# A change to a kernel

A Trainium2 kernel in raw Bass. Each change is traced through the code before it is run; then its result is given, and at the end why.

## The inputs

From the reference program:

~~~python
kernel_name = 'mk_conv_preact_d1_conv_nhwc384_r2_e948ff'
_drawn_inputs = setup_inputs
def setup_inputs(seed: int=0):
    np.random.seed(seed)
    _w = jnp.asarray
    def _rec_inputs():
        import jax
        import jax.numpy as jnp
        _gk = jax.random.key(seed)
        x = -9.26e-05 + 0.9999 * jax.random.normal(jax.random.fold_in(_gk, 1), (1, 128, 192, 192), jnp.float32)
        return x
    x = _rec_inputs()
    def _L0_conv_setup():
        import jax, jax.numpy as jnp
        import numpy as np
        N_HEAD = 12
        SCALING = 0.17677669529663687
        key = jax.random.key(seed)
        ks = jax.random.split(key, 6)
        B, R, C, E = (1, 128, 192, 192)
        s = 1.0 / np.sqrt(E)
        return {'x': jax.random.normal(ks[0], (B, R, C, E), dtype=jnp.float32), 'Wq': jax.random.normal(ks[1], (E, E), dtype=jnp.float32) * s, 'Wk': jax.random.normal(ks[2], (E, E), dtype=jnp.float32) * s, 'Wv': jax.random.normal(ks[3], (E, E), dtype=jnp.float32) * s, 'Wq_s': jax.random.normal(ks[4], (E, E), dtype=jnp.float32) * s, 'Wk_s': jax.random.normal(ks[5], (E, E), dtype=jnp.float32) * s, 'res_mask': jnp.ones((B, C), dtype=jnp.int32), 'seq_mask': jnp.ones((B, R), dtype=jnp.int32)}
    _L0_conv_all = _L0_conv_setup()
    _L0_conv_in = {k: v for k, v in _L0_conv_all.items() if k in ('Wq', 'Wk', 'Wv', 'Wq_s', 'Wk_s', 'res_mask', 'seq_mask')}
    del _L0_conv_all
    return {'x': x, 'L0_conv_Wq': _L0_conv_in['Wq'], 'L0_conv_Wk': _L0_conv_in['Wk'], 'L0_conv_Wv': _L0_conv_in['Wv'], 'L0_conv_Wq_s': _L0_conv_in['Wq_s'], 'L0_conv_Wk_s': _L0_conv_in['Wk_s'], 'L0_conv_res_mask': _L0_conv_in['res_mask'], 'L0_conv_seq_mask': _L0_conv_in['seq_mask']}
def setup_inputs(seed=0):
    import zlib
    import numpy as np
    out = dict(_drawn_inputs(seed))
    spreads = {}
    factors = {'L0_conv_Wq': 8.0, 'L0_conv_Wk': 8.0, 'L0_conv_Wq_s': 8.0, 'L0_conv_Wk_s': 8.0}
    for name, (base, spread) in spreads.items():
        noise = np.random.default_rng([zlib.crc32(name.encode()), seed]).standard_normal(out[name].shape)
        drawn = base * np.exp(spread * noise) if base else spread * noise
        out[name] = jnp.asarray(drawn.astype(out[name].dtype))
    for name, factor in factors.items():
        out[name] = (out[name] * factor).astype(out[name].dtype)
    return out
~~~

## The kernel

This version passes the check below. Parts that the changes do not touch are left out, as marked.

~~~python
import concourse.bass as bass
from concourse import mybir
from contextlib import ExitStack
fp32 = mybir.dt.float32
fp16 = mybir.dt.float16
int32 = mybir.dt.int32
ALU = mybir.AluOpType
ACT = mybir.ActivationFunctionType
AX = mybir.AxisListType
R, C, E, H = 128, 192, 192, 12
D = E // H
G, GC = 32, E // 32
P = 128
E1 = E - P
HALF = H // 2
EH = HALF * D
FMAX = 3.4028234663852886e38
EPS = 1e-5
U_SCALE = 0.125
SW_SCALE = 2.0
CI = 8
SI = (2, 4)
CW = (2 * EH + E, 2 * EH)
RI = 16
NRC = R // RI
NCH = C // CI
XC = 32
NXC = C // XC
WQ, WK, WV, WQS, WKS = range(5)
def row_column_attention(nc, x, wq, wk, wv, wqs, wks, res_mask, seq_mask, out):
    xs = x.rearrange("b r c e -> (b r) c e")
    outs = out.rearrange("b r c e -> (b r) c e")
    xt_dram = nc.dram_tensor("xt_scratch", [NCH // 2, P, 6 * CI * R], fp16, kind="Internal").ap()
    v0_dram = nc.dram_tensor("v0_scratch", [P, R, 2 * E], fp16, kind="Internal").ap()
    v1_dram = nc.dram_tensor("v1_scratch", [2, E1, R, E], fp16, kind="Internal").ap()
    ctx = ExitStack()
    with ctx:
        def sb(name, shape, dt=fp32):
            return ctx.enter_context(nc.sbuf_tensor(name, shape, dt))
        def sem(name):
            return ctx.enter_context(nc.semaphore(name))
        BIG = sb("BIG", [P, C * E])
        X = BIG[:, :]
        AR = C * E // 2
        QA = BIG[:, 0:AR].bitcast(fp16).rearrange("p (m s) -> p m s", s=2 * C)
        KA = BIG[:, AR:2 * AR].bitcast(fp16).rearrange("p (m s) -> p m s", s=2 * C)
        TT = [BIG[:, c * CI * E:(c + 1) * CI * E].bitcast(fp16).rearrange("p (s t n) -> p t s n", t=3, s=2)
              for c in range(NCH)]
        VN = 3 * RI * E // 2
# ... lines 50 to 53 left out
        XO = [BIG[:, AR + 2 * k * RI * E:AR + 2 * (k + 1) * RI * E].rearrange("p (t r e) -> p t r e", t=2, e=E)
              for k in range(3)]
        EXTRA = sb("EXTRA", [P, 10496])
        place = [0]
        def part(n):
            place[0] += n
            return EXTRA[:, place[0] - n:place[0]]
        UH0, UL0, UH1, UL1 = (part(C * H // 2).bitcast(fp16) for _ in range(4))
        after_u = place[0]
        XN = [part(CI * E).rearrange("p (t n) -> p t n", t=3) for _ in range(3)]
        place[0] = after_u
        W = part(5 * 2 * E).rearrange("p (w t n) -> p w t n", w=5, t=2)
        ST = part(G * NXC * 6).rearrange("p (g c s) -> p g c s", g=G, c=NXC)
        WKT = part(2 * 256).rearrange("p (t n) -> p t n", t=2)
        QM = part(4 * C).rearrange("p (t a n) -> p t a n", t=2, a=2)
        X0 = part(2 * E).rearrange("p (t n) -> p t n", t=2)
        QX = part(2 * C).rearrange("p (t n) -> p t n", t=2)
        AB = part(2 * 256).rearrange("p (t n) -> p t n", t=2)
        row_i = part(C).bitcast(int32)
        place[0] = 0
        XT = [part(3 * CI * R // 2).bitcast(fp16) for _ in range(2)]
        at_first = place[0]
        VS = [part(CI * E).bitcast(fp16).rearrange("p (i s) -> p i s", s=2 * E) for _ in range(2)]
        at_tq = place[0]
        TQ = [[part(4 * EH) for _ in range(4)]]
        TQ = [[q[:, 0:SI[h] * EH].rearrange("p (m i) -> p m i", i=SI[h]) for q in TQ[0]] for h in range(2)]
        FLAT = part(C * H)
        AT = [EXTRA[:, o:o + HALF * 2 * C].bitcast(fp16).rearrange("p (h t n) -> p h t n", h=HALF, t=2)
              for o in (at_first, 0)]
        place[0] = at_tq
        LG = [part(2 * 256).rearrange("p (t n) -> p t n", t=2) for _ in range(2)]
        LLOW = [part(C) for _ in range(2)]
        OLOW = [EXTRA[:, at_tq + k * 512:at_tq + (k + 1) * 512] for k in range(3)]
        SW = sb("SW", [P, C * H])
        DM = SW[:, 0:G * 2 * NXC].rearrange("p (g k) -> p g k", g=G)
        WP = sb("WP", [P, 2, 2, sum(CW)], fp16)
        ident = sb("ident", [P, P])
        ones = sb("ones", [P, P])
        M01 = sb("M01", [P, 2, C])
        NEG = sb("NEG", [P, 2, C])
        small = sb("small", [P, 512])
        sp = [0]
        def col(n):
            sp[0] += n
            return small[:, sp[0] - n:sp[0]]
# ... lines 99 to 102 left out
        parity = col(2)
        mx5, m5t, mxb, rv5, d5 = col(5), col(1), col(5), col(5), col(5)
        alpha = col(1)
        s1, mean, s2, s3, var, y, t_n, y2 = (col(G) for _ in range(8))
        abc = col(6)
# ... lines 108 to 110 left out
        PS = ctx.enter_context(nc.psum_tensor("PS", [P, 8, 512], fp32))
        s_x = [sem(f"x_loaded{c}") for c in range(NXC)]
        s_params = sem("params_loaded")
        STORES = 16 * 7
        N_PARAMS = 5 * 3 + 2 + 4
        s_zero = sem("tiles_zeroed")
        s_const = sem("constants_ready")
        s_dve = sem("vector_step")
# ... lines 119 to 122 left out
        s_wsc = sem("weights_scaled")
        s_wh = sem("weight_highs_ready")
        s_wl = sem("weight_lows_ready")
        s_wkt = sem("wks_and_x0_transposed")
# ... lines 127 to 133 left out
        s_abT = sem("scale_shift_columns_psum")
        s_x0n = sem("x0_normalised")
        s_qs = sem("row_queries_psum")
        s_qm = sem("row_queries_masked")
        s_u = sem("score_vectors_psum")
        s_uh = sem("score_vector_highs")
        s_ul = sem("score_vectors_split")
        s_tr = sem("x_transposed")
# ... lines 142 to 145 left out
        s_xc = sem("xnT_odd_tile_ready")
# ... lines 147 to 155 left out
        s_xt = [[sem(f"xt{h}_loaded{b}") for b in range(2)] for h in range(2)]
        s_pj = [sem(f"projected{h}") for h in range(2)]
        s_kvh = [sem(f"kv_highs{h}") for h in range(2)]
        s_kvl = [sem(f"kv_lows{h}") for h in range(2)]
# ... lines 160 to 162 left out
        s_vs = [sem(f"v_stored{b}") for b in range(2)]
# ... lines 164 to 179 left out
        def when(eng, s, value):
            if not isinstance(value, int) or value > 0:
                eng.wait_ge(s, value)
        NG = [C // n for n in SI]
        SPT = [2 * CI // n for n in SI]
        def projected(h, g):
            ps = PS[:, 2 * (g % 4):2 * (g % 4) + 2, :]
            return ps if h == 0 else ps.rearrange("p a (b n) -> p (a b) n", b=2)
        REGIONS = [(0, P // (2 * CI), C + E1), (P // (2 * CI), C // (2 * CI), E1)]
        def u_out(eng, pu, k, high):
            for rows, dst_h, dst_l, n, src in (
                    (slice(0, P), UH0, UL0, H, lambda q: q[:, :, 0:C]),
                    (slice(0, E1), UH1, UL1, 2 * H, lambda q: q[:, :, C:2 * C:2]),
                    (slice(E1, P), UH1, UL1, 2 * H, lambda q: q[:, :, C + 1:2 * C:2])):
                off = 4 * k + (H if rows.start else 0)
                s = src(pu[rows]).rearrange("p h i -> p i h")
                dh = dst_h[rows].rearrange("p (i s) -> p i s", s=n)[:, :, off:off + 4]
                dl = dst_l[rows].rearrange("p (i s) -> p i s", s=n)[:, :, off:off + 4]
                if high:
                    ins = eng.activation(dh, s, ACT.Copy, scale=U_SCALE)
                else:
                    ins = eng.scalar_tensor_tensor(dl, s, U_SCALE, dh, ALU.mult, ALU.subtract)
            return ins
        W_PARTS = ((0, WQ, 0, EH), (EH, WK, 0, EH), (2 * EH, WV, 0, E),
                   (CW[0], WQ, EH, EH), (CW[0] + EH, WK, EH, EH))
        placed = {"load_v": 0, "load_x": 0}
        BPC = H
        block = ctx.enter_context(nc.Block())
        @block.sync
        def _(sp):
# ... lines 210 to 214 left out
            for c in range(0, NCH, 2):
# ... lines 216 to 225 left out
                for s in range(2):
                    to = rest[s * E1:(s + 1) * E1]
                    sp.dma_start(to[:, :, 0, :], mixed[0:E1, s::2, :]).then_inc(s_sp, 16)
                    sp.dma_start(to[:, :, 1, :], odd[E1:P, s::2, :]).then_inc(s_sp, 16)
            sp.wait_ge(s_sc, NCH)
            sp.wait_ge(s_sp, STORES * NCH // 2)
            for h in range(2):
                def load_xt(t, b):
                    pair = xt_dram[bass.ds(t, 1), :, :].rearrange("a p n -> p (a n)")
                    n0, n1 = 2 * CI * R, 4 * CI * R
                    sp.dma_start(XT[b][:, 0:n0], pair[:, b * n0:(b + 1) * n0]).then_inc(s_xt[h][b], 16)
                    sp.dma_start(XT[b][:, n0:], pair[:, n1 + b * CI * R:n1 + (b + 1) * CI * R]
                                 ).then_inc(s_xt[h][b], 16)
                def store_v(c, b, second):
                    for k in range(2):
                        if not second:
                            cols = slice(k * CI // 2, (k + 1) * CI // 2)
                            sp.dma_start(v0_dram[bass.ds(c * CI + k * CI // 2, CI // 2), :, :]
                                         .rearrange("i r s -> r i s"), VS[b][:, cols, :]).then_inc(s_vs[b], 16)
                        else:
                            sp.dma_start(v1_dram[k, bass.ds(c * CI - P, CI), :, :].rearrange("i r s -> r i s"),
                                         VS[b][:, :, k * E:(k + 1) * E]).then_inc(s_vs[b], 16)
                load_xt(0, 0)
                load_xt(0, 1)
                def chunk(t, b, second):
                    c = 2 * t + b
                    sp.wait_ge(s_pj[h], (c - 1) * (CI // SI[h]))
                    load_xt(t, b)
                    if h == 0:
                        sp.wait_ge(s_kvl[h], (c - 1) * (CI // SI[h]))
                        store_v(c - 2, b, second)
                with sp.Fori(1, 9) as t:
                    chunk(t, 0, False)
                    chunk(t, 1, False)
                with sp.Fori(9, 12) as t:
                    chunk(t, 0, True)
                    chunk(t, 1, True)
                if h == 0:
                    for b in range(2):
                        sp.wait_ge(s_kvl[h], (NCH - 1 + b) * (CI // SI[h]))
                        store_v(NCH - 2 + b, b, True)
            def load_v(n):
                k, r0 = n % 4, n * RI
                sp.dma_start(V0[k], v0_dram[:, r0:r0 + RI, :].rearrange("j r (s e) -> j r s e", s=2)
                             ).then_inc(s_vl[k], 16)
                sp.dma_start(V1[k], v1_dram[:, :, r0:r0 + RI, :].rearrange("s j r e -> (s j) r e")
                             ).then_inc(s_vl[k], 16)
            def load_x(n):
                k, rows = n % 3, slice(n * RI, (n + 1) * RI)
                sp.dma_start(XO[k][:, 0, :, :], xs[rows, 0:P, :].rearrange("r i e -> i r e")).then_inc(s_xl[k], 16)
                sp.dma_start(XO[k][0:E1, 1, :, :], xs[rows, P:C, :].rearrange("r i e -> i r e")
                             ).then_inc(s_xl[k], 16)
            for b in range(2):
                sp.wait_ge(s_vs[b], 32 * (NCH // 2))
# ... lines 280 to 302 left out
        def _(pool):
# ... lines 304 to 319 left out
            for h in range(2):
                for t0, t1, low in REGIONS:
# ... lines 322 to 337 left out
        def _(act):
# ... lines 339 to 350 left out
            act.wait_ge(s_wsc, 1)
# ... lines 352 to 356 left out
            act.wait_ge(s_const, 4)
            for k in range(3):
                act.wait_ge(s_u, k + 1)
                pu = PS[:, 4 * (k % 2):4 * (k % 2) + 4, :]
                u_out(nc.scalar, pu, k, True).then_inc(s_uh, 1)
            def xn_high(c):
                act.wait_ge(s_xn, c + 1)
                act.wait_ge(s_xc, c + 1)
                nc.scalar.copy(TT[c][:, :, 0, :], XN[c % 3]).then_inc(s_h, 1)
            act.wait_ge(s_ul, 3)
            act.wait_ge(s_wl, len(W_PARTS))
            for c in range(NCH):
# ... lines 369 to 371 left out
                nc.scalar.activation(XN[c % 3][:, 2, :], PS[:, 3 * (c % 2) + 2, :], ACT.Identity,
                                     bias=abc[:, 5:6], scale=abc[:, 2:3]).then_inc(s_xc, 1)
                if c:
                    xn_high(c - 1)
            xn_high(NCH - 1)
            act.wait_ge(s_ssh, 1)
            nc.scalar.activation(FLAT, FLAT, ACT.Exp).then_inc(s_sex, 1)
            act.wait_ge(s_swt, 1)
            nc.scalar.copy(SW[:, :], PS[:, 0:5, :].rearrange("p a b -> p (a b)")[:, 0:C * H]).then_inc(s_sw, 1)
            for h in range(2):
                def q_high(n, g):
                    act.wait_ge(s_tq[h], n + 1)
                    nc.scalar.copy(QA[:, :, bass.ds(SI[h] * n, SI[h])], TQ[h][g % 4]).then_inc(s_qh[h], 1)
                def body(t):
                    for g in range(SPT[h]):
                        n = SPT[h] * t + g
                        ps = projected(h, g)
                        b, at = divmod(g * SI[h], CI)
                        act.wait_ge(s_pj[h], n + 1)
                        if h == 0:
                            if at == 0:
                                when(act, s_vs[b], 32 * t)
                            nc.scalar.copy(VS[b][:, at:at + SI[h], 0:E],
                                           ps[:, :, 2 * EH:2 * EH + E]).then_inc(s_kvh[h], 1)
                        nc.scalar.copy(KA[:, :, bass.ds(SI[h] * n, SI[h])],
                                       ps[:, :, EH:2 * EH].rearrange("p i m -> p m i")).then_inc(s_kvh[h], 1)
                        if g or not isinstance(t, int):
                            q_high(n - 1, g - 1)
                body(0)
                with act.Fori(1, NCH // 2) as t:
                    body(t)
                q_high(NG[h] - 1, SPT[h] - 1)
                for b in range(2):
                    act.wait_ge(s_vs[b], 32 * (NCH // 2))
                def attention_high(k):
                    act.wait_ge(s_att[h], k + 1)
                    nc.scalar.copy(AT[h][:, k, :, 0:C],
                                   PS[:, 4 + k % 2, 0:2 * C].rearrange("p (t n) -> p t n", t=2)
                                   ).then_inc(s_ath[h], 1)
# ... lines 411 to 425 left out
        def _(dve):
            v = nc.vector
            count = [0]
            def step(ins):
                count[0] += 1
                ins.then_inc(s_dve, 1)
                dve.wait_ge(s_dve, count[0])
            dve.wait_ge(s_const, 4)
# ... lines 434 to 449 left out
            step(v.reciprocal(rv5, mxb))
            v.tensor_tensor(W.rearrange("p w t n -> p w (t n)"), W.rearrange("p w t n -> p w (t n)"),
                            rv5.unsqueeze(2).to_broadcast([P, 5, 2 * E]), ALU.mult).then_inc(s_wsc, 1)
# ... lines 453 to 459 left out
            for c in range(NXC):
                dve.wait_ge(s_x[c], 16)
                xv = X[:, c * XC * E:(c + 1) * XC * E].rearrange("p (i e) -> p i e", e=E)
                for g in range(G):
                    ins = v.bn_stats(ST[:, g, c, :], xv[:, :, g * GC:(g + 1) * GC])
            step(ins)
            sv = ST.rearrange("p g c (a s) -> p g (c a) s", s=3)
            K = 2 * NXC
# ... lines 468 to 486 left out
            for k, q in enumerate((y, y2)):
                step(v.tensor_copy(AB[:, k, 0:E].rearrange("p (g s) -> p g s", s=GC),
                                   q.unsqueeze(2).to_broadcast([P, G, GC])))
            v.tensor_copy(AB[:, :, E:256], AB[:, :, 0:E1]).then_inc(s_ab, 1)
            dve.wait_ge(s_abT, 1)
            step(v.tensor_copy(abc, PS[:, 1, 0:6]))
            v.tensor_scalar(QX[:, 0, :], PS[:, 3, 0:C], abc[:, 0:1], abc[:, 3:4], ALU.mult, ALU.add)
            v.tensor_scalar(QX[0:E1, 1, :], PS[0:E1, 3, C:2 * C], abc[0:E1, 1:2], abc[0:E1, 4:5],
                            ALU.mult, ALU.add).then_inc(s_x0n, 1)
            dve.wait_ge(s_qs, 1)
            for a in range(2):
                v.tensor_scalar(QM[:, 0, a, :], PS[:, 0, 0:C], parity[:, a:a + 1], None, ALU.mult)
            for a in range(2):
                ins = v.tensor_scalar(QM[0:E1, 1, a, :], PS[0:E1, 0, C:2 * C], parity[0:E1, a:a + 1], None,
                                      ALU.mult)
            ins.then_inc(s_qm, 1)
            for k in range(3):
                dve.wait_ge(s_uh, k + 1)
                u_out(v, PS[:, 4 * (k % 2):4 * (k % 2) + 4, :], k, False).then_inc(s_ul, 1)
            def score(c):
                dve.wait_ge(s_sc, c + 1)
                v.tensor_scalar(SW[:, c * CI * H:(c + 1) * CI * H], PS[:, 6 + c % 2, 0:CI * H],
                                seqscale, seqneg, ALU.mult, ALU.add).then_inc(s_se, 1)
            def low(c):
                dve.wait_ge(s_h, c + 1)
                v.tensor_tensor(TT[c][:, 0, 1, :], XN[c % 3][:, 0, :], TT[c][:, 0, 0, :],
                                ALU.subtract).then_inc(s_ld, 1)
            dve.wait_ge(s_wl, len(W_PARTS))
            for c in range(NCH):
# ... lines 516 to 524 left out
                if c >= 4:
                    score(c - 4)
            low(NCH - 2)
            low(NCH - 1)
            for c in range(NCH - 4, NCH):
                score(c)
# ... lines 531 to 541 left out
            for h in range(2):
                def body(t):
                    for g in range(SPT[h]):
                        n = SPT[h] * t + g
                        si = SI[h]
                        ps = projected(h, g)
                        b, at = divmod(g * si, CI)
                        dve.wait_ge(s_kvh[h], (2 - h) * (n + 1))
                        when(dve, s_ql[h], n - 3)
                        swv = SW[:, bass.ds(si * n * H, si * H)].rearrange("p (i m) -> p m i", m=H)
                        swv = swv[:, h * HALF:(h + 1) * HALF, :]
                        v.tensor_tensor(TQ[h][g % 4].rearrange("p (m d) i -> p m d i", d=D),
                                        ps[:, :, 0:EH].rearrange("p i (m d) -> p m d i", d=D),
                                        swv.unsqueeze(2).to_broadcast([P, HALF, D, si]),
                                        ALU.mult).then_inc(s_tq[h], 1)
                        if h == 0:
                            vs = VS[b][:, at:at + si, :]
                            v.tensor_tensor(vs[:, :, E:2 * E], ps[:, :, 2 * EH:2 * EH + E], vs[:, :, 0:E],
                                            ALU.subtract)
                        v.tensor_tensor(KA[:, :, bass.ds(si * n + C, si)],
                                        ps[:, :, EH:2 * EH].rearrange("p i m -> p m i"),
                                        KA[:, :, bass.ds(si * n, si)], ALU.subtract).then_inc(s_kvl[h], 1)
                body(0)
                with dve.Fori(1, NCH // 2) as t:
# ... lines 566 to 569 left out
                def attention_low(k):
                    dve.wait_ge(s_ath[h], k + 1)
                    pa = PS[:, 4 + k % 2, 0:2 * C].rearrange("p (t n) -> p t n", t=2)
                    for lo, hi, to in ((P, C, C), (0, P, C + E1)):
                        ins = v.tensor_tensor(AT[h][:, k, :, to:to + hi - lo], pa[:, :, lo:hi],
                                              AT[h][:, k, :, lo:hi], ALU.subtract)
                    ins.then_inc(s_atl[h], 1)
# ... lines 577 to 614 left out
        def _(pe):
# ... lines 616 to 628 left out
            nc.tensor.transpose(PS[:, 3, 0:P], X0[:, 0, 0:P], ident[:, :])
            nc.tensor.transpose(PS[:, 3, P:C], X0[0:E1, 1, 0:P], ident[0:E1, 0:E1])
            nc.tensor.transpose(PS[0:E1, 3, C:C + P], X0[:, 0, P:E], ident[:, :])
            nc.tensor.transpose(PS[0:E1, 3, C + P:2 * C], X0[0:E1, 1, P:E], ident[0:E1, 0:E1]).then_inc(s_wkt, 1)
            pe.wait_ge(s_st1, 1)
            mm(PS[:, 1, 0:G], ones[:, :], s1, start=True, stop=True).then_inc(s_mm1, 1)
            pe.wait_ge(s_st2, 1)
            mm(PS[:, 0, 0:G], ones[:, :], s2, start=True, stop=True).then_inc(s_mm2, 1)
            pe.wait_ge(s_ab, 1)
            for k in range(2):
                for t, e0 in enumerate((0, P, E1)):
                    ins = mm(PS[:, 1, 3 * k + t:3 * k + t + 1], AB[0:1, k, e0:e0 + P],
                             ones[0:1, 0:1], start=True, stop=True)
            ins.then_inc(s_abT, 1)
            pe.wait_ge(s_x0n, 1)
            for m, (lo, n) in enumerate(((0, P), (P, E1))):
                po = PS[0:n, 0, m * C:(m + 1) * C]
                mm(po, W[:, WQS, 0, lo:lo + n], QX[:, 0, :], start=True, stop=False)
                ins = mm(po, W[0:E1, WQS, 1, lo:lo + n], QX[0:E1, 1, :], start=False, stop=True)
            ins.then_inc(s_qs, 1)
            pe.wait_ge(s_qm, 1)
            for hd in range(H):
                t, row, par, k = hd // 8, 32 * ((hd % 8) // 2), hd % 2, hd // 4
                if hd % 4 == 0 and k >= 2:
                    pe.wait_ge(s_ul, k - 1)
                bank = 4 * (k % 2) + hd % 4
                for o, n, e0, cols in ((0, C // 2, 0, QM[row:row + 32, t, par, 0:C:2]),
                                       (C // 2, C // 2, E1, QM[row:row + 32, t, par, 1:C:2]),
                                       (C, C, P, QM[row:row + 32, t, par, :])):
                    ins = mm(PS[:, bank, o:o + n], WKT[row:row + 32, t, e0:e0 + P], cols, start=True, stop=True)
                if hd % 4 == 3:
                    ins.then_inc(s_u, 1)
            pe.wait_ge(s_ul, 3)
            def scores(c):
                b = c % 2
                pe.wait_ge(s_l, c + 1)
                pe.wait_ge(s_ld, c + 1)
                when(pe, s_se, c - 1)
                first = True
                for q in range(CI // 2):
                    j = c * CI // 2 + q
                    for a in range(2):
                        for s, u in ((0, UH0), (0, UL0), (1, UH0)):
                            mm(PS[:, 6 + b, (2 * q + a) * H:(2 * q + a + 1) * H],
                               TT[c][:, 2 * a, s, q * P:(q + 1) * P],
                               u[:, (a * C // 2 + j) * H:(a * C // 2 + j + 1) * H],
                               start=first, stop=False, skip_group_check=True)
                            first = False
                    for s, u in ((0, UH1), (0, UL1), (1, UH1)):
                        ins = mm(PS[:, 6 + b, 2 * q * H:(2 * q + 2) * H], TT[c][:, 1, s, q * P:(q + 1) * P],
                                 u[:, j * 2 * H:(j + 1) * 2 * H], start=False, stop=True,
                                 skip_group_check=True)
                ins.then_inc(s_sc, 1)
            for c in range(NCH):
# ... lines 683 to 691 left out
                if c >= 3:
                    scores(c - 3)
            for c in range(NCH - 3, NCH):
                scores(c)
            pe.wait_ge(s_se, NCH)
            for k in range(18):
                ins = nc.tensor.transpose(PS[:, k // 4, (k % 4) * P:(k % 4 + 1) * P],
# ... lines 699 to 707 left out
            for h in range(2):
                wc = slice(h * CW[0], h * CW[0] + CW[h])
                def body(t):
                    for g in range(SPT[h]):
                        n = SPT[h] * t + g
                        b, at = divmod(g * SI[h], CI)
                        if at == 0:
                            pe.wait_ge(s_xt[h][b], 32 * (t + 1))
                        when(pe, s_kvl[h], n - 3)
                        ps = projected(h, g)
                        for i in range(SI[h]):
                            il = at + i
                            po = ps[:, i, 0:CW[h]]
                            slot = (il % 2) * (CI // 2) + il // 2
                            xh0 = XT[b][:, slot * R:(slot + 1) * R]
                            xl0 = XT[b][:, (CI + slot) * R:(CI + slot + 1) * R]
                            x1 = XT[b][:, (2 * CI + slot) * R:(2 * CI + slot + 1) * R]
                            mm(po, xh0, WP[:, 0, 0, wc], start=True, stop=False)
                            mm(po, xh0, WP[:, 1, 0, wc], start=False, stop=False)
                            mm(po, xl0, WP[:, 0, 0, wc], start=False, stop=False)
                            mm(po, x1, WP[:, 0, 1, wc], start=False, stop=False)
                            ins = mm(po, x1, WP[:, 1, 1, wc], start=False, stop=True)
                        ins.then_inc(s_pj[h], 1)
                body(0)
                with pe.Fori(1, NCH // 2) as t:
                    body(t)
                def transposes(k):
                    lg = LG[k % 2]
                    pe.wait_ge(s_at[h], k + 1)
                    when(pe, s_atl[h], k - 1)
                    pb = PS[:, 4 + k % 2, :]
                    nc.tensor.transpose(pb[:, 0:P], lg[:, 0, 0:P], ident[:, :])
                    nc.tensor.transpose(pb[:, P:C], lg[0:E1, 1, 0:P], ident[0:E1, 0:E1])
                    nc.tensor.transpose(pb[:, C:C + P], lg[:, 0, P:256], ident[:, :])
                    nc.tensor.transpose(pb[:, C + P:2 * C], lg[0:E1, 1, P:256],
                                        ident[0:E1, 0:E1]).then_inc(s_att[h], 1)
# ... lines 744 to 785 left out
_INS = ["x", "L0_conv_Wq", "L0_conv_Wk", "L0_conv_Wv", "L0_conv_Wq_s", "L0_conv_Wk_s",
        "L0_conv_res_mask", "L0_conv_seq_mask"]
def kernel(**inputs):
# ... lines 789 to 794 left out
    for name in _INS:
        a = _np.ascontiguousarray(inputs[name])
        arrays[f"in_{name}"] = a
        args.append(nc.dram_tensor(f"in_{name}", a.shape, _mybir.dt.from_np(a.dtype), kind="ExternalInput").ap())
    args.append(nc.dram_tensor("out_x", (1, R, C, E), _mybir.dt.float32, kind="ExternalOutput").ap())
# ... lines 800 to 803 left out
~~~

## The check

Each version is built for the chip and then run in the instruction-level simulator with its race detector on. The run must end, and the outputs must be finite and agree with the reference within bounds. A version can fail by a data race, a semaphore race, a deadlock, NaN or inf, wrong values, a read of memory that it has not written, or a refusal by the build. The simulator fills memory that was never written with NaN and refuses most reads of bytes that still belong to an earlier tile.

## Change 1, to the kernel above

~~~diff
--- before.py
+++ after.py
@@ -20,6 +20,7 @@
 SW_SCALE = 2.0
 CI = 8
 SI = (2, 4)
+NXT = (2, 4)
 CW = (2 * EH + E, 2 * EH)
 RI = 16
 NRC = R // RI
@@ -62,22 +63,22 @@
         after_u = place[0]
         XN = [part(CI * E).rearrange("p (t n) -> p t n", t=3) for _ in range(3)]
         place[0] = after_u
-        W = part(5 * 2 * E).rearrange("p (w t n) -> p w t n", w=5, t=2)
         ST = part(G * NXC * 6).rearrange("p (g c s) -> p g c s", g=G, c=NXC)
+        X0 = part(2 * E).rearrange("p (t n) -> p t n", t=2)
+        AB = part(2 * 256).rearrange("p (t n) -> p t n", t=2)
+        row_i = part(C).bitcast(int32)
+        DM = part(G * 2 * NXC).rearrange("p (g k) -> p g k", g=G)
+        place[0] = after_u + 3 * CI * E
         WKT = part(2 * 256).rearrange("p (t n) -> p t n", t=2)
         QM = part(4 * C).rearrange("p (t a n) -> p t a n", t=2, a=2)
-        X0 = part(2 * E).rearrange("p (t n) -> p t n", t=2)
-        QX = part(2 * C).rearrange("p (t n) -> p t n", t=2)
-        AB = part(2 * 256).rearrange("p (t n) -> p t n", t=2)
-        row_i = part(C).bitcast(int32)
         place[0] = 0
-        XT = [part(3 * CI * R // 2).bitcast(fp16) for _ in range(2)]
+        XT = [part(3 * CI * R // 2).bitcast(fp16) for _ in range(4)]
+        VS = [q.rearrange("p (i s) -> p i s", s=2 * E) for q in XT[2:4]]
         at_first = place[0]
-        VS = [part(CI * E).bitcast(fp16).rearrange("p (i s) -> p i s", s=2 * E) for _ in range(2)]
+        FLAT = part(C * H)
         at_tq = place[0]
-        TQ = [[part(4 * EH) for _ in range(4)]]
-        TQ = [[q[:, 0:SI[h] * EH].rearrange("p (m i) -> p m i", i=SI[h]) for q in TQ[0]] for h in range(2)]
-        FLAT = part(C * H)
+        TQ = [part(4 * EH) for _ in range(4)]
+        TQ = [[q[:, 0:SI[h] * EH].rearrange("p (m i) -> p m i", i=SI[h]) for q in TQ] for h in range(2)]
         AT = [EXTRA[:, o:o + HALF * 2 * C].bitcast(fp16).rearrange("p (h t n) -> p h t n", h=HALF, t=2)
               for o in (at_first, 0)]
         place[0] = at_tq
@@ -85,7 +86,8 @@
         LLOW = [part(C) for _ in range(2)]
         OLOW = [EXTRA[:, at_tq + k * 512:at_tq + (k + 1) * 512] for k in range(3)]
         SW = sb("SW", [P, C * H])
-        DM = SW[:, 0:G * 2 * NXC].rearrange("p (g k) -> p g k", g=G)
+        W = SW[:, 0:5 * 2 * E].rearrange("p (w t n) -> p w t n", w=5, t=2)
+        QX = SW[:, 5 * 2 * E:6 * 2 * E].rearrange("p (t n) -> p t n", t=2)
         WP = sb("WP", [P, 2, 2, sum(CW)], fp16)
         ident = sb("ident", [P, P])
         ones = sb("ones", [P, P])
@@ -120,6 +122,7 @@
         s_wmaxT = sem("weight_max_transposed")
         s_wd = sem("weight_max_diagonal")
         s_wb = sem("weight_max_everywhere")
+        s_rv = sem("weight_scales_ready")
         s_wsc = sem("weights_scaled")
         s_wh = sem("weight_highs_ready")
         s_wl = sem("weight_lows_ready")
@@ -153,7 +156,7 @@
         s_snm = sem("row_weights_normalised")
         s_swt = sem("row_weights_psum")
         s_sw = sem("row_weights_ready")
-        s_xt = [[sem(f"xt{h}_loaded{b}") for b in range(2)] for h in range(2)]
+        s_xt = [[sem(f"xt{h}_loaded{b}") for b in range(NXT[h])] for h in range(2)]
         s_pj = [sem(f"projected{h}") for h in range(2)]
         s_kvh = [sem(f"kv_highs{h}") for h in range(2)]
         s_kvl = [sem(f"kv_lows{h}") for h in range(2)]
@@ -181,20 +184,21 @@
             if not isinstance(value, int) or value > 0:
                 eng.wait_ge(s, value)
         NG = [C // n for n in SI]
-        SPT = [2 * CI // n for n in SI]
+        SPT = [NXT[h] * CI // SI[h] for h in range(2)]
+        TURNS = [NCH // n for n in NXT]
         def projected(h, g):
             ps = PS[:, 2 * (g % 4):2 * (g % 4) + 2, :]
             return ps if h == 0 else ps.rearrange("p a (b n) -> p (a b) n", b=2)
-        REGIONS = [(0, P // (2 * CI), C + E1), (P // (2 * CI), C // (2 * CI), E1)]
+        REGIONS = [[(0, P // (n * CI), C + E1), (P // (n * CI), TURNS[h], E1)] for h, n in enumerate(NXT)]
         def u_out(eng, pu, k, high):
             for rows, dst_h, dst_l, n, src in (
                     (slice(0, P), UH0, UL0, H, lambda q: q[:, :, 0:C]),
                     (slice(0, E1), UH1, UL1, 2 * H, lambda q: q[:, :, C:2 * C:2]),
                     (slice(E1, P), UH1, UL1, 2 * H, lambda q: q[:, :, C + 1:2 * C:2])):
-                off = 4 * k + (H if rows.start else 0)
+                off = 2 * k + (H if rows.start else 0)
                 s = src(pu[rows]).rearrange("p h i -> p i h")
-                dh = dst_h[rows].rearrange("p (i s) -> p i s", s=n)[:, :, off:off + 4]
-                dl = dst_l[rows].rearrange("p (i s) -> p i s", s=n)[:, :, off:off + 4]
+                dh = dst_h[rows].rearrange("p (i s) -> p i s", s=n)[:, :, off:off + 2]
+                dl = dst_l[rows].rearrange("p (i s) -> p i s", s=n)[:, :, off:off + 2]
                 if high:
                     ins = eng.activation(dh, s, ACT.Copy, scale=U_SCALE)
                 else:
@@ -202,6 +206,12 @@
             return ins
         W_PARTS = ((0, WQ, 0, EH), (EH, WK, 0, EH), (2 * EH, WV, 0, E),
                    (CW[0], WQ, EH, EH), (CW[0] + EH, WK, EH, EH))
+        U_AT = [1, 2, 3, 4, 5, 6]
+        scored_at, scored = {}, 0
+        for c in range(8, NCH + 1):
+            last = NCH if c == NCH else min(scored + 2, c - 2)
+            scored_at[c] = list(range(scored, last))
+            scored = last
         placed = {"load_v": 0, "load_x": 0}
         BPC = H
         block = ctx.enter_context(nc.Block())
@@ -229,41 +239,45 @@
                     sp.dma_start(to[:, :, 1, :], odd[E1:P, s::2, :]).then_inc(s_sp, 16)
             sp.wait_ge(s_sc, NCH)
             sp.wait_ge(s_sp, STORES * NCH // 2)
-            for h in range(2):
-                def load_xt(t, b):
-                    pair = xt_dram[bass.ds(t, 1), :, :].rearrange("a p n -> p (a n)")
-                    n0, n1 = 2 * CI * R, 4 * CI * R
-                    sp.dma_start(XT[b][:, 0:n0], pair[:, b * n0:(b + 1) * n0]).then_inc(s_xt[h][b], 16)
-                    sp.dma_start(XT[b][:, n0:], pair[:, n1 + b * CI * R:n1 + (b + 1) * CI * R]
-                                 ).then_inc(s_xt[h][b], 16)
-                def store_v(c, b, second):
+            def load_xt(h, pair, odd, b):
+                src = xt_dram[bass.ds(pair, 1), :, :].rearrange("a p n -> p (a n)")
+                n0, n1 = 2 * CI * R, 4 * CI * R
+                sp.dma_start(XT[b][:, 0:n0], src[:, odd * n0:(odd + 1) * n0]).then_inc(s_xt[h][b], 16)
+                sp.dma_start(XT[b][:, n0:], src[:, n1 + odd * CI * R:n1 + (odd + 1) * CI * R]
+                             ).then_inc(s_xt[h][b], 16)
+            def store_v(c, b, second):
+                for k in range(2):
+                    if not second:
+                        cols = slice(k * CI // 2, (k + 1) * CI // 2)
+                        sp.dma_start(v0_dram[bass.ds(c * CI + k * CI // 2, CI // 2), :, :]
+                                     .rearrange("i r s -> r i s"), VS[b][:, cols, :]).then_inc(s_vs[b], 16)
+                    else:
+                        sp.dma_start(v1_dram[k, bass.ds(c * CI - P, CI), :, :].rearrange("i r s -> r i s"),
+                                     VS[b][:, :, k * E:(k + 1) * E]).then_inc(s_vs[b], 16)
+            def first(t, b, second):
+                c = 2 * t + b
+                sp.wait_ge(s_pj[0], (c - 1) * (CI // SI[0]))
+                load_xt(0, t, b, b)
+                sp.wait_ge(s_kvl[0], (c - 1) * (CI // SI[0]))
+                store_v(c - 2, b, second)
+            for b in range(2):
+                load_xt(0, 0, b, b)
+            for t0, t1, second in ((1, 9, False), (9, TURNS[0], True)):
+                with sp.Fori(t0, t1) as t:
+                    for b in range(2):
+                        first(t, b, second)
+            for b in range(2):
+                sp.wait_ge(s_kvl[0], (NCH - 1 + b) * (CI // SI[0]))
+                store_v(NCH - 2 + b, b, True)
+            for b in range(4):
+                if b == 2:
                     for k in range(2):
-                        if not second:
-                            cols = slice(k * CI // 2, (k + 1) * CI // 2)
-                            sp.dma_start(v0_dram[bass.ds(c * CI + k * CI // 2, CI // 2), :, :]
-                                         .rearrange("i r s -> r i s"), VS[b][:, cols, :]).then_inc(s_vs[b], 16)
-                        else:
-                            sp.dma_start(v1_dram[k, bass.ds(c * CI - P, CI), :, :].rearrange("i r s -> r i s"),
-                                         VS[b][:, :, k * E:(k + 1) * E]).then_inc(s_vs[b], 16)
-                load_xt(0, 0)
-                load_xt(0, 1)
-                def chunk(t, b, second):
-                    c = 2 * t + b
-                    sp.wait_ge(s_pj[h], (c - 1) * (CI // SI[h]))
-                    load_xt(t, b)
-                    if h == 0:
-                        sp.wait_ge(s_kvl[h], (c - 1) * (CI // SI[h]))
-                        store_v(c - 2, b, second)
-                with sp.Fori(1, 9) as t:
-                    chunk(t, 0, False)
-                    chunk(t, 1, False)
-                with sp.Fori(9, 12) as t:
-                    chunk(t, 0, True)
-                    chunk(t, 1, True)
-                if h == 0:
-                    for b in range(2):
-                        sp.wait_ge(s_kvl[h], (NCH - 1 + b) * (CI // SI[h]))
-                        store_v(NCH - 2 + b, b, True)
+                        sp.wait_ge(s_vs[k], 32 * (NCH // 2))
+                load_xt(1, b // 2, b % 2, b)
+            with sp.Fori(1, TURNS[1]) as t:
+                for b in range(4):
+                    sp.wait_ge(s_pj[1], (4 * t + b - 3) * (CI // SI[1]))
+                    load_xt(1, 2 * t + b // 2, b % 2, b)
             def load_v(n):
                 k, r0 = n % 4, n * RI
                 sp.dma_start(V0[k], v0_dram[:, r0:r0 + RI, :].rearrange("j r (s e) -> j r s e", s=2)
@@ -275,8 +289,6 @@
                 sp.dma_start(XO[k][:, 0, :, :], xs[rows, 0:P, :].rearrange("r i e -> i r e")).then_inc(s_xl[k], 16)
                 sp.dma_start(XO[k][0:E1, 1, :, :], xs[rows, P:C, :].rearrange("r i e -> i r e")
                              ).then_inc(s_xl[k], 16)
-            for b in range(2):
-                sp.wait_ge(s_vs[b], 32 * (NCH // 2))
             for k, then in enumerate(((), (load_v,), (load_x, load_v), (), (load_x, load_v), (load_v, load_x))):
                 if then:
                     sp.wait_ge(s_qk[1], k + 1)
@@ -318,7 +330,7 @@
                 pool.tensor_tensor(TT[c][:, 1:3, 1, :], XN[c % 3][:, 1:3, :], TT[c][:, 1:3, 0, :],
                                    ALU.subtract).then_inc(s_l, 1)
             for h in range(2):
-                for t0, t1, low in REGIONS:
+                for t0, t1, low in REGIONS[h]:
                     with pool.Fori(t0, t1) as t:
                         for g in range(SPT[h]):
                             n = SPT[h] * t + g
@@ -348,23 +360,22 @@
             act.dma_start(res_i[0:E1, 1:2], res_mask[:, P:C].rearrange("a r -> r a")).then_inc(s_params, 16)
             act.dma_start(row_i, res_mask.partition_broadcast(P).rearrange("p a r -> p (a r)")
                           ).then_inc(s_params, 16)
+            act.wait_ge(s_rv, 1)
+            for k in range(5):
+                ins = nc.scalar.mul(W[:, k, :, :], W[:, k, :, :], rv5[:, k:k + 1])
+            ins.then_inc(s_wsc, 1)
             act.wait_ge(s_wsc, 1)
             for col0, w, w0, n in W_PARTS:
                 ins = nc.scalar.copy(WP[:, 0, :, col0:col0 + n], W[:, w, :, w0:w0 + n])
             ins.then_inc(s_wh, 1)
             act.wait_ge(s_var, 1)
             nc.scalar.activation(t_n, var, ACT.Sqrt).then_inc(s_std, 1)
-            act.wait_ge(s_const, 4)
-            for k in range(3):
-                act.wait_ge(s_u, k + 1)
-                pu = PS[:, 4 * (k % 2):4 * (k % 2) + 4, :]
-                u_out(nc.scalar, pu, k, True).then_inc(s_uh, 1)
             def xn_high(c):
                 act.wait_ge(s_xn, c + 1)
                 act.wait_ge(s_xc, c + 1)
                 nc.scalar.copy(TT[c][:, :, 0, :], XN[c % 3]).then_inc(s_h, 1)
-            act.wait_ge(s_ul, 3)
-            act.wait_ge(s_wl, len(W_PARTS))
+            act.wait_ge(s_const, 4)
+            act.wait_ge(s_x0n, 1)
             for c in range(NCH):
                 act.wait_ge(s_tr, c + 1)
                 when(act, s_l, c - 2)
@@ -373,6 +384,10 @@
                                      bias=abc[:, 5:6], scale=abc[:, 2:3]).then_inc(s_xc, 1)
                 if c:
                     xn_high(c - 1)
+                if c in U_AT:
+                    k = U_AT.index(c)
+                    act.wait_ge(s_u, k + 1)
+                    u_out(nc.scalar, PS[:, 6:8, :], k, True).then_inc(s_uh, 1)
             xn_high(NCH - 1)
             act.wait_ge(s_ssh, 1)
             nc.scalar.activation(FLAT, FLAT, ACT.Exp).then_inc(s_sex, 1)
@@ -398,11 +413,9 @@
                         if g or not isinstance(t, int):
                             q_high(n - 1, g - 1)
                 body(0)
-                with act.Fori(1, NCH // 2) as t:
+                with act.Fori(1, TURNS[h]) as t:
                     body(t)
                 q_high(NG[h] - 1, SPT[h] - 1)
-                for b in range(2):
-                    act.wait_ge(s_vs[b], 32 * (NCH // 2))
                 def attention_high(k):
                     act.wait_ge(s_att[h], k + 1)
                     nc.scalar.copy(AT[h][:, k, :, 0:C],
@@ -430,6 +443,13 @@
                 count[0] += 1
                 ins.then_inc(s_dve, 1)
                 dve.wait_ge(s_dve, count[0])
+            def statistics(c):
+                dve.wait_ge(s_x[c], 16)
+                xv = X[:, c * XC * E:(c + 1) * XC * E].rearrange("p (i e) -> p i e", e=E)
+                for g in range(G):
+                    ins = v.bn_stats(ST[:, g, c, :], xv[:, :, g * GC:(g + 1) * GC])
+                return ins
+            statistics(0)
             dve.wait_ge(s_const, 4)
             dve.wait_ge(s_params, 16 * N_PARAMS)
             v.tensor_scalar(res01, res_i[:, :], 0, None, ALU.not_equal)
@@ -447,9 +467,7 @@
             v.tensor_scalar(d5[0:5, :], ident[0:5, 0:5], m5t[0:5, :], None, ALU.mult).then_inc(s_wd, 1)
             dve.wait_ge(s_wb, 1)
             step(v.tensor_scalar(mxb, PS[:, 1, 0:5], 1e-30, None, ALU.max))
-            step(v.reciprocal(rv5, mxb))
-            v.tensor_tensor(W.rearrange("p w t n -> p w (t n)"), W.rearrange("p w t n -> p w (t n)"),
-                            rv5.unsqueeze(2).to_broadcast([P, 5, 2 * E]), ALU.mult).then_inc(s_wsc, 1)
+            v.reciprocal(rv5, mxb).then_inc(s_rv, 1)
             step(v.tensor_tensor(alpha, mxb[:, WQ:WQ + 1], mxb[:, WK:WK + 1], ALU.mult))
             step(v.tensor_scalar(alpha, alpha, 0.17677669529663687 / C ** 0.5 / SW_SCALE, None, ALU.mult))
             step(v.tensor_tensor(seqscale, mxb[:, WQS:WQS + 1], mxb[:, WKS:WKS + 1], ALU.mult))
@@ -457,11 +475,8 @@
             dve.wait_ge(s_wkt, 1)
             v.tensor_copy(WKT[:, 0, :], PS[:, 2, 0:256])
             step(v.tensor_copy(WKT[0:E1, 1, :], PS[0:E1, 2, 256:512]))
-            for c in range(NXC):
-                dve.wait_ge(s_x[c], 16)
-                xv = X[:, c * XC * E:(c + 1) * XC * E].rearrange("p (i e) -> p i e", e=E)
-                for g in range(G):
-                    ins = v.bn_stats(ST[:, g, c, :], xv[:, :, g * GC:(g + 1) * GC])
+            for c in range(1, NXC):
+                ins = statistics(c)
             step(ins)
             sv = ST.rearrange("p g c (a s) -> p g (c a) s", s=3)
             K = 2 * NXC
@@ -489,21 +504,20 @@
                                    q.unsqueeze(2).to_broadcast([P, G, GC])))
             v.tensor_copy(AB[:, :, E:256], AB[:, :, 0:E1]).then_inc(s_ab, 1)
             dve.wait_ge(s_abT, 1)
-            step(v.tensor_copy(abc, PS[:, 1, 0:6]))
-            v.tensor_scalar(QX[:, 0, :], PS[:, 3, 0:C], abc[:, 0:1], abc[:, 3:4], ALU.mult, ALU.add)
-            v.tensor_scalar(QX[0:E1, 1, :], PS[0:E1, 3, C:2 * C], abc[0:E1, 1:2], abc[0:E1, 4:5],
+            step(v.tensor_copy(abc, PS[:, 7, 0:6]))
+            v.tensor_scalar(QX[:, 0, :], PS[:, 6, 0:C], abc[:, 0:1], abc[:, 3:4], ALU.mult, ALU.add)
+            v.tensor_scalar(QX[0:E1, 1, :], PS[0:E1, 6, C:2 * C], abc[0:E1, 1:2], abc[0:E1, 4:5],
                             ALU.mult, ALU.add).then_inc(s_x0n, 1)
             dve.wait_ge(s_qs, 1)
             for a in range(2):
-                v.tensor_scalar(QM[:, 0, a, :], PS[:, 0, 0:C], parity[:, a:a + 1], None, ALU.mult)
+                v.tensor_scalar(QM[:, 0, a, :], PS[:, 7, 0:C], parity[:, a:a + 1], None, ALU.mult)
             for a in range(2):
-                ins = v.tensor_scalar(QM[0:E1, 1, a, :], PS[0:E1, 0, C:2 * C], parity[0:E1, a:a + 1], None,
+                ins = v.tensor_scalar(QM[0:E1, 1, a, :], PS[0:E1, 7, C:2 * C], parity[0:E1, a:a + 1], None,
                                       ALU.mult)
             ins.then_inc(s_qm, 1)
-            for k in range(3):
-                dve.wait_ge(s_uh, k + 1)
-                u_out(v, PS[:, 4 * (k % 2):4 * (k % 2) + 4, :], k, False).then_inc(s_ul, 1)
             def score(c):
+                if c == 0:
+                    dve.wait_ge(s_wl, len(W_PARTS))
                 dve.wait_ge(s_sc, c + 1)
                 v.tensor_scalar(SW[:, c * CI * H:(c + 1) * CI * H], PS[:, 6 + c % 2, 0:CI * H],
                                 seqscale, seqneg, ALU.mult, ALU.add).then_inc(s_se, 1)
@@ -511,7 +525,6 @@
                 dve.wait_ge(s_h, c + 1)
                 v.tensor_tensor(TT[c][:, 0, 1, :], XN[c % 3][:, 0, :], TT[c][:, 0, 0, :],
                                 ALU.subtract).then_inc(s_ld, 1)
-            dve.wait_ge(s_wl, len(W_PARTS))
             for c in range(NCH):
                 dve.wait_ge(s_tr, c + 1)
                 when(dve, s_l, c - 2)
@@ -522,12 +535,17 @@
                 ins.then_inc(s_xn, 1)
                 if c >= 2:
                     low(c - 2)
-                if c >= 4:
-                    score(c - 4)
+                if c in U_AT:
+                    k = U_AT.index(c)
+                    dve.wait_ge(s_uh, k + 1)
+                    u_out(v, PS[:, 6:8, :], k, False).then_inc(s_ul, 1)
+                for k in scored_at.get(c - 1, ()):
+                    score(k)
             low(NCH - 2)
             low(NCH - 1)
-            for c in range(NCH - 4, NCH):
-                score(c)
+            for c in (NCH - 1, NCH):
+                for k in scored_at[c]:
+                    score(k)
             flat = FLAT.rearrange("p (k r) -> p k r", r=R)
             st = PS[:, 0:5, :].rearrange("p a b -> p (a b)")[:, 0:C * H].rearrange("p (k r) -> p k r", r=R)
             dve.wait_ge(s_stt, 1)
@@ -562,7 +580,7 @@
                                         ps[:, :, EH:2 * EH].rearrange("p i m -> p m i"),
                                         KA[:, :, bass.ds(si * n, si)], ALU.subtract).then_inc(s_kvl[h], 1)
                 body(0)
-                with dve.Fori(1, NCH // 2) as t:
+                with dve.Fori(1, TURNS[h]) as t:
                     body(t)
                 dve.wait_ge(s_ql[h], NG[h])
                 for b in range(2):
@@ -626,10 +644,10 @@
             nc.tensor.transpose(PS[0:E1, 2, 256:384], W[:, WKS, 0, P:E], ident[:, :])
             nc.tensor.transpose(PS[0:E1, 2, 384:448], W[0:E1, WKS, 1, P:E], ident[0:E1, 0:E1])
             nc.tensor.transpose(PS[0:E1, 2, 448:512], W[0:E1, WKS, 0, P:E], ident[0:E1, 0:E1])
-            nc.tensor.transpose(PS[:, 3, 0:P], X0[:, 0, 0:P], ident[:, :])
-            nc.tensor.transpose(PS[:, 3, P:C], X0[0:E1, 1, 0:P], ident[0:E1, 0:E1])
-            nc.tensor.transpose(PS[0:E1, 3, C:C + P], X0[:, 0, P:E], ident[:, :])
-            nc.tensor.transpose(PS[0:E1, 3, C + P:2 * C], X0[0:E1, 1, P:E], ident[0:E1, 0:E1]).then_inc(s_wkt, 1)
+            nc.tensor.transpose(PS[:, 6, 0:P], X0[:, 0, 0:P], ident[:, :])
+            nc.tensor.transpose(PS[:, 6, P:C], X0[0:E1, 1, 0:P], ident[0:E1, 0:E1])
+            nc.tensor.transpose(PS[0:E1, 6, C:C + P], X0[:, 0, P:E], ident[:, :])
+            nc.tensor.transpose(PS[0:E1, 6, C + P:2 * C], X0[0:E1, 1, P:E], ident[0:E1, 0:E1]).then_inc(s_wkt, 1)
             pe.wait_ge(s_st1, 1)
             mm(PS[:, 1, 0:G], ones[:, :], s1, start=True, stop=True).then_inc(s_mm1, 1)
             pe.wait_ge(s_st2, 1)
@@ -637,32 +655,32 @@
             pe.wait_ge(s_ab, 1)
             for k in range(2):
                 for t, e0 in enumerate((0, P, E1)):
-                    ins = mm(PS[:, 1, 3 * k + t:3 * k + t + 1], AB[0:1, k, e0:e0 + P],
+                    ins = mm(PS[:, 7, 3 * k + t:3 * k + t + 1], AB[0:1, k, e0:e0 + P],
                              ones[0:1, 0:1], start=True, stop=True)
             ins.then_inc(s_abT, 1)
-            pe.wait_ge(s_x0n, 1)
-            for m, (lo, n) in enumerate(((0, P), (P, E1))):
-                po = PS[0:n, 0, m * C:(m + 1) * C]
-                mm(po, W[:, WQS, 0, lo:lo + n], QX[:, 0, :], start=True, stop=False)
-                ins = mm(po, W[0:E1, WQS, 1, lo:lo + n], QX[0:E1, 1, :], start=False, stop=True)
-            ins.then_inc(s_qs, 1)
-            pe.wait_ge(s_qm, 1)
-            for hd in range(H):
-                t, row, par, k = hd // 8, 32 * ((hd % 8) // 2), hd % 2, hd // 4
-                if hd % 4 == 0 and k >= 2:
-                    pe.wait_ge(s_ul, k - 1)
-                bank = 4 * (k % 2) + hd % 4
-                for o, n, e0, cols in ((0, C // 2, 0, QM[row:row + 32, t, par, 0:C:2]),
-                                       (C // 2, C // 2, E1, QM[row:row + 32, t, par, 1:C:2]),
-                                       (C, C, P, QM[row:row + 32, t, par, :])):
-                    ins = mm(PS[:, bank, o:o + n], WKT[row:row + 32, t, e0:e0 + P], cols, start=True, stop=True)
-                if hd % 4 == 3:
-                    ins.then_inc(s_u, 1)
-            pe.wait_ge(s_ul, 3)
+            def row_queries():
+                pe.wait_ge(s_x0n, 1)
+                for m, (lo, n) in enumerate(((0, P), (P, E1))):
+                    po = PS[0:n, 7, m * C:(m + 1) * C]
+                    mm(po, W[:, WQS, 0, lo:lo + n], QX[:, 0, :], start=True, stop=False)
+                    ins = mm(po, W[0:E1, WQS, 1, lo:lo + n], QX[0:E1, 1, :], start=False, stop=True)
+                ins.then_inc(s_qs, 1)
+            def score_vectors(k):
+                pe.wait_ge(s_qm, 1)
+                when(pe, s_ul, k)
+                for hd in (2 * k, 2 * k + 1):
+                    t, row, par = hd // 8, 32 * ((hd % 8) // 2), hd % 2
+                    for o, n, e0, cols in ((0, C // 2, 0, QM[row:row + 32, t, par, 0:C:2]),
+                                           (C // 2, C // 2, E1, QM[row:row + 32, t, par, 1:C:2]),
+                                           (C, C, P, QM[row:row + 32, t, par, :])):
+                        ins = mm(PS[:, 6 + par, o:o + n], WKT[row:row + 32, t, e0:e0 + P], cols,
+                                 start=True, stop=True)
+                ins.then_inc(s_u, 1)
             def scores(c):
                 b = c % 2
                 pe.wait_ge(s_l, c + 1)
                 pe.wait_ge(s_ld, c + 1)
+                pe.wait_ge(s_ul, len(U_AT))
                 when(pe, s_se, c - 1)
                 first = True
                 for q in range(CI // 2):
@@ -689,10 +707,14 @@
                         ins = nc.tensor.transpose(PS[:, 3 * b + k, q * P:(q + 1) * P], X[:, at:at + P],
                                                   ident[:, :])
                 ins.then_inc(s_tr, 1)
-                if c >= 3:
-                    scores(c - 3)
-            for c in range(NCH - 3, NCH):
-                scores(c)
+                if c == 0:
+                    row_queries()
+                if c in U_AT:
+                    score_vectors(U_AT.index(c))
+                for k in scored_at.get(c, ()):
+                    scores(k)
+            for k in scored_at[NCH]:
+                scores(k)
             pe.wait_ge(s_se, NCH)
             for k in range(18):
                 ins = nc.tensor.transpose(PS[:, k // 4, (k % 4) * P:(k % 4 + 1) * P],
@@ -729,7 +751,7 @@
                             ins = mm(po, x1, WP[:, 1, 1, wc], start=False, stop=True)
                         ins.then_inc(s_pj[h], 1)
                 body(0)
-                with pe.Fori(1, NCH // 2) as t:
+                with pe.Fori(1, TURNS[h]) as t:
                     body(t)
                 def transposes(k):
                     lg = LG[k % 2]
~~~

### Trace

1. Hunks, in order.
 - `NXT = (2, 4)`: chunks per turn for each half.
 - EXTRA setup layout: W and QX move to SW; DM moves from SW to EXTRA; X0, AB and row_i move; WKT and QM go past XN.
 - EXTRA late layout: four XT, VS aliased on XT[2:4], FLAT at `at_first`.
 - `s_rv` added; `s_xt[1]` gets four semaphores; `SPT` now uses `NXT[h]`, `TURNS` is added and `REGIONS` becomes per half.
 - `u_out` handles two heads; `U_AT` and `scored_at` are added.
 - sync: loads and stores rewritten; the `s_vs` wait moves.
 - pool: `REGIONS[h]`.
 - act: scales W; its `s_ul` and `s_wl` waits and the `s_vs` waits before `attention_high` go; `s_x0n` is added; u highs move into the chunk loop.
 - vector: `statistics(0)` early; banks 6 and 7; u lows in the loop; new score order.
 - tensor: X0 transposes to bank 6, columns and row queries to bank 7, score vectors in banks 6 and 7 within the loop.

2. Setup offsets in fp32 words. U takes 4 × 1152 = 4608. XN is 4608..9216 in three pieces of 1536. ST 4608..5760, X0 ..6144, AB ..6656, row_i ..6848, DM ..7232. WKT 9216..9728, QM 9728..10496, exactly the end of EXTRA. W is SW 0..1920 and QX 1920..2304, exactly the size of SW.

3. Does XN overwrite live setup data? ACT writes XN[0] plane 2 (5632..6144) after `act.wait_ge(s_x0n, 1)`. That increment follows DVE's wait on `s_abT`, so PE has read AB. X0 was read before `s_wkt`, which DVE waited on earlier, and ST and DM are used by DVE's statistics before AB is built. DVE's own XN writes come later in its queue, after its own wait on `s_abT`, which follows PE's wait on `s_ab` and so covers DVE's statistics too. WKT and QM lie outside XN and survive the score vectors. The reader of row_i is left out; its place in the mask setup cannot be confirmed, though XN[1] is first written at chunk 1.

4. Does score overwrite W or QX? `score(0)` waits `s_wl` for all five parts and `s_sc`. PE's reads of WQS and QX end at `s_qs`, which DVE waited on; ACT's copies end at `s_wh`. PE's WKS transposes end at `s_wkt`. SW chunk 23 ends at 2304. Closed by those waits.

5. W scaling on ACT. `v.reciprocal(rv5, mxb).then_inc(s_rv, 1)` precedes `act.wait_ge(s_rv, 1)`. Five `nc.scalar.mul` with a [P,1] scale follow; the Trainium skill allows a per-partition pointer scale. The last increments `s_wsc`, ACT is strict FIFO, and ACT waits before copying W. DVE's later alpha reads mxb, already stepped, and not rv5. Dependency cycle? DVE needs `s_wkt` from PE, which needs scaled W from ACT, which needs only `s_rv`: no cycle.

6. Early `statistics(0)` waits `s_x[0]` at 16 and writes ST chunk 0. Pool's zeroing lines are left out; in the printed layout ST shares no word with W or X0. The later loop runs c = 1..5, and its last instruction is stepped before ST is read.

7. PSUM before the loop. Bank 6 holds X0 transposed, read by DVE before `s_x0n`. Bank 7 holds the six columns, copied to abc before `s_x0n`. `row_queries` waits `s_x0n`, so it may reuse bank 7. QM reads bank 7 and increments `s_qm`; `score_vectors(0)` waits that before writing 6 and 7.
 Chunk 0 transposes write banks 0..2 without the old `s_ul` wait. Bank 1's mxb and sums, bank 0's sums and bank 2's WKT source are all read by DVE before `s_ab`, which PE waited on. That conflict does not arise.

8. Score vectors. k = 0 computes heads 0 and 1; k = 3 heads 6 and 7; k = 5 heads 10 and 11. `bank 6 + par` gives one bank per head. `off = 2 * k` places two adjacent columns, so k = 0..5 fills 0..11 and, with H added, 12..23. ACT reads after `s_u`, DVE after `s_uh`, PE's next k after `s_ul` reaches k. ACT and DVE therefore never read the pair together. `scores` waits `s_ul` ≥ 6 before reading U or writing bank 6.

9. Can the loop lock? At PE trip 2, `score_vectors(1)` needs `s_ul` = 1 from DVE trip 1, which needs ACT trip 1, which needs `s_tr` = 2, XN of chunk 0 and `s_u` = 1: all issued before. Trip 6 has the same shape.
 scored_at is 8:[0,1], 9:[2,3], 10:[4,5], 11:[6,7], 12:[8,9], 13:[10], then [c−3], 23:[20], 24:[21,22,23].
 PE trip 9: `scores(2)` needs `s_se` ≥ 1. DVE trip 9 gives it after `s_tr` = 10, issued by PE just before. PE trip 12: `scores(9)` needs `s_ld` ≥ 10, from `low(9)` at DVE trip 11, and `s_se` ≥ 8, from DVE trip 12's scores 6 and 7. Trip 13 needs `s_ld` 11 (DVE trip 12) and `s_se` 9 (DVE trip 13). The tail: `scores(21)` needs `s_se` 20, given by score 19 on DVE trip 23; `scores(22)` needs 21 from score 20; `scores(23)` needs 22 from score 21. No cycle, and banks 6 and 7 alternate behind `s_se` ≥ c−1.

10. Late layout: XT[0..3] 0..6144 (1536 each), VS 3072..6144, FLAT 6144..8448, TQ 8448..9984, LG and LLOW 8448..9856, OLOW to 9984, AT[0] 6144..8448, AT[1] 0..2304. VS is 3072 fp16, 8 × 384. FLAT covers XN[1] and part of XN[2], but the softmax follows all scores, whose `s_l` and `s_ld` waits close XN reads. AT[0] now covers only FLAT, so ACT's removed `s_vs` wait protected a overlap that no longer exists. AT[0] does not meet XT or TQ in half 1. AT[1] meets XT[0] and XT[1] only after PE's projections, which precede its transposes in order.

11. Half 0 loads: c = 2 waits `s_pj` 4, c = 23 waits 88, correct for two buffers. Stores 0..21 in the loops, 22 and 23 after `s_kvl` 92 and 96. The 96 proves PE is done with XT before half 1 loads b = 0 and 1. For b = 2 both `s_vs` reach 384, so all stores have read VS; ACT and DVE uses precede those stores. The same waits still come before `load_v`.

12. Half 1: `SPT[1]` = 8, `TURNS[1]` = 6, 48 groups. Chunk 4 waits `s_pj` ≥ 2, chunk 13 (t = 3, b = 1) ≥ 20, chunk 23 ≥ 40: each equals 2(c−3), so chunk c−4 is read. Pair 2t + b//2 and parity b%2 name chunk c; for 23 that is pair 11, odd. PE waits `s_xt[1][b]` ≥ 32(t+1). n%4 = g%4 still holds, including the −1 index on TQ. REGIONS[1] is (0,4),(4,6), splitting at 128 columns. Pool's body is left out but uses those trip numbers.

13. Semaphore races: each XT reload of a buffer follows `s_pj`, after PE's wait on the prior 32; the four semaphores keep buffers apart. The `s_vs` thresholds are full counts of all issued stores.

14. No fault is found. The riskiest new access is half 1's DMA into XT[2] and XT[3], which are VS; `sp.wait_ge(s_vs[k], 32 * (NCH // 2))` closes it. Next is the in-loop use of banks 6 and 7, closed by `s_ul`. The remaining doubt is in left-out lines (row_i, zeroing). The forecast is a pass.

Verdict before the run: it passes the check (chance of passing: 85 in 100).

### Result

The version passed the check.

## Why change 1 passed

A near version failed with a data race:

~~~text
RaceCondition: Single-core race (core 0)
READ(small) without proper synchronization with prior op WRITE(small) which is DVE instruction #229, but this READ is only synchronized with DVE instructions through #228.
Prior Instruction I-2352 : DVE TensorCopy wait:S[scale_shift_columns_psum]>=1 out=[dt.float32@small_set+285:[[512, 128], [1, 6]]] in=[dt.float32@PS_set+3584:[[4096, 128], [1, 6]]]  update:S[vector_step]++1
[cut]
~~~

From that version to this one:

~~~diff
--- before.py
+++ after.py
@@ -376,4 +376,5 @@
                 nc.scalar.copy(TT[c][:, :, 0, :], XN[c % 3]).then_inc(s_h, 1)
             act.wait_ge(s_const, 4)
+            act.wait_ge(s_x0n, 1)
             for c in range(NCH):
                 act.wait_ge(s_tr, c + 1)
~~~

The weakest place is ACT's first read of `abc`, as `bias=abc[:, 5:6], scale=abc[:, 2:3]`. Before the change ACT waited on `s_u` and `s_ul` ahead of the chunk loop. `s_u` came from PE after `s_qm`, which DVE raised after `s_qs`, itself after PE's wait on `s_x0n`; so the copy into `abc` was ordered before ACT's read. The change moves ACT's `s_u` waits into the loop, after the read, and drops its `s_ul` wait.

At chunk 0 `act.wait_ge(s_tr, c + 1)` reaches only PE's transposes, which follow PE's wait on `s_ab`. That orders DVE's copy into AB, but not the next instruction, `step(v.tensor_copy(abc, PS[:, 7, 0:6]))`. The added `act.wait_ge(s_x0n, 1)` closes this: DVE steps the `abc` copy, then builds QX and raises `s_x0n`.

The near version differs by this one line. Its message names the write: a DVE TensorCopy waiting on `scale_shift_columns_psum`, six columns from PS offset 3584, which is 7 × 512, bank 7. The reader's instruction is cut, but the only line that differs is a wait on ACT, and ACT's first printed read of `abc` after that line is chunk 0's activation. "only synchronized with DVE instructions through #228" fits the AB copy just before #229. The rule comes from the message: a read must be ordered after the write it depends on. The code supplies the missing order.

On a chip. No chip run of this version is shown, and a pass in the simulator leaves that open.

The trace in hindsight. Step 3 names the deciding line, `act.wait_ge(s_x0n, 1)`, but uses it for XN[0] over the setup buffers. Step 7 adds that the columns are "copied to abc before `s_x0n`". Neither asks what orders ACT's read of `abc`, the one place the near version shows to break, and step 14 ranks the XT[2] and XT[3] loads as riskiest instead. Steps 3 (row_i), 6 (zeroing) and 12 (Pool body) rested on left-out lines; the pass settles those doubts for the simulator only. The offsets, score schedule and load thresholds recount correctly.

To carry over. When waits are moved past an engine's first use of a value, trace whether the remaining waits reach the write of every operand, including per-partition bias and scale columns: here `s_tr` reaches only DVE's copy into AB, one instruction before the copy into `abc`.
